# A change to a kernel

A Trainium2 kernel in raw Bass. Each change is traced through the code before it is run; then its result is given, and at the end why.

## The inputs

From the reference program:

~~~python
kernel_name = 'mk_adj_resnorm_d1_adj_r2_b8f45a'
_drawn_inputs = setup_inputs
def setup_inputs(seed: int=0):
    np.random.seed(seed)
    _w = jnp.asarray
    def _rec_inputs():
        import jax
        import jax.numpy as jnp
        _gk = jax.random.key(seed)
        x = -0.0005146 + 1 * jax.random.normal(jax.random.fold_in(_gk, 1), (8, 1024, 128), jnp.float32)
        _w = (1.0 + jnp.arange(1024, dtype=jnp.float32)) ** (-0.5)
        _w = _w / _w.mean()
        _pij = jnp.clip(0.00390625 * _w[:, None] * _w[None, :], 0.0, 1.0)
        _a = jax.random.uniform(jax.random.fold_in(_gk, 2), (8, 1024, 1024)) < _pij
        adj = _a.astype(jnp.int32)
        return (x, adj)
    x, adj = _rec_inputs()
    def _L0_gnn_setup():
        import jax, jax.numpy as jnp
        import numpy as np
        B, N, C, OUT, S = (4, 1024, 128, 128, 25)
        DENSITY = 0.008
        key = jax.random.key(seed)
        kA, kX, kW = jax.random.split(key, 3)
        A = jax.random.bernoulli(kA, DENSITY, (B, N, N)).astype(jnp.int32)
        X = jax.random.normal(kX, (B, N, C), dtype=jnp.float32)
        W = jax.random.normal(kW, (2 * C, OUT), dtype=jnp.float32) * np.float32(1.0 / np.sqrt(2 * C))
        b = jnp.zeros((OUT,), dtype=jnp.float32)
        return {'A': A, 'X': X, 'W': W, 'b': b}
    _L0_gnn_all = _L0_gnn_setup()
    _L0_gnn_in = {k: v for k, v in _L0_gnn_all.items() if k in ('W', 'b')}
    del _L0_gnn_all
    return {'x': x, 'adj': adj, 'L0_gnn_W': _L0_gnn_in['W'], 'L0_gnn_b': _L0_gnn_in['b']}
def setup_inputs(seed=0):
    import zlib
    import numpy as np
    out = dict(_drawn_inputs(seed))
    spreads = {'L0_gnn_b': (0.0, 0.1)}
    factors = {}
    for name, (base, spread) in spreads.items():
        noise = np.random.default_rng([zlib.crc32(name.encode()), seed]).standard_normal(out[name].shape)
        drawn = base * np.exp(spread * noise) if base else spread * noise
        out[name] = jnp.asarray(drawn.astype(out[name].dtype))
    for name, factor in factors.items():
        out[name] = (out[name] * factor).astype(out[name].dtype)
    return out
~~~

## The kernel

This version passes the check below. Parts that the changes do not touch are left out, as marked.

~~~python
from contextlib import ExitStack
import numpy as np
import concourse.bass as bass
from concourse import mybir
ALU = mybir.AluOpType
ACT = mybir.ActivationFunctionType
AX = mybir.AxisListType
F32 = mybir.dt.float32
F16 = mybir.dt.float16
BF16 = mybir.dt.bfloat16
I32 = mybir.dt.int32
U32 = mybir.dt.uint32
P = 128
B, N, C = 8, 1024, 128
S = 25
T = N // P
EPS = 1e-5
BIG = 3.0e38
BITS = 8
G = N // BITS
GB = P // BITS
PK = GB + 1
CLS = S + 2
TABLE = N + 1
FULL = 10
HALF = 4
QUARTER = S - FULL - HALF
N_HALF, N_QUARTER = HALF // 2, -(-QUARTER // 4)
SLOTS = [FULL + N_HALF + N_QUARTER, 7, 5, 4, 3, 3, 2, 1]
PAIR = {1: 2, 5: 6}
SWAPPED = list(PAIR.values())
GATHERS = [SLOTS[t] - (t in SWAPPED) for t in range(T)]
FIRST = [sum(GATHERS[:t]) for t in range(T + 1)]
LIMIT = [2.0 * N] * CLS
# ... lines 35 to 39 left out
V0 = 32
V1 = 8
NV = V0 + (T - 1) * V1
ORDER = list(range(2, T)) + [1]
GROUP = {}
# ... lines 45 to 49 left out
NG = GROUP[0] + S
EARLY, LATE = [1, 2, 3], [4, 5, 6, 7]
LAST = [[0, 1, 2], [3], [4], [5], [6, 7]]
def sort_groups(n):
    return [(0, 1, 1), (4, 8, 2), (1, 4, 3)] if isinstance(n, int) and n == 0 else [(0, 4, 2), (4, 8, 3)]
SPARE = 5
NF = N_HALF + N_QUARTER
FOLD = NV
def column(t, k):
    return V0 + V1 * (t - 1) + k
CONST = {}
# ... lines 61 to 65 left out
NCONST = _at
# ... lines 67 to 69 left out
    def put(name, a):
        c[:, CONST[name][0]:CONST[name][1]] = a
# ... lines 72 to 87 left out
def gnn_kernel(nc, x, x_t, table, adj_t, w, bias, const, out):
    with ExitStack() as ctx:
        def sb(name, shape, dt):
            return ctx.enter_context(nc.sbuf_tensor(name, shape, dt))
        def bank(name):
            return ctx.enter_context(nc.psum_tensor(name, [P, 512], F32))
        def sem(name):
            return ctx.enter_context(nc.semaphore(name))
# ... lines 96 to 98 left out
        before = sb("before", [P, P], BF16)
# ... lines 100 to 116 left out
        above = sb("above", [P, T, CLS], BF16)
# ... lines 118 to 127 left out
        floor = sb("floor", [P, B, T], F32)
# ... lines 129 to 132 left out
        tops = sb("tops", [P, GROUP[0] + V0], F32)
# ... lines 134 to 138 left out
        near = sb("near", [P, NV + NF], F32)
        index = sb("index", [P, 2, NV + NF], U32)
        rows = sb("rows", [P, FIRST[T], C], F32)
        head = sb("head", [P, 7, C], F32)
        agg = sb("agg", [P, T, C], F32)
# ... lines 144 to 150 left out
        mean_var = sb("mean_var", [P, T, 2], F32)
        std = sb("std", [P, T], F32)
        inv_std = sb("inv_std", [P, T], F32)
        shift = sb("shift", [P, T], F32)
# ... lines 155 to 158 left out
        sp_agg = sb("sp_agg", [P, 2, T, C], F32)
        banks = [bank(f"bank{i}") for i in range(8)]
        PER = [3, 3, 2]
        def bits_ps(i):
            return banks[i][:, 0:PER[i] * T * PK].rearrange("p (t j k) -> p t j k", t=PER[i], k=PK)
# ... lines 164 to 176 left out
        s_class = sem("classes_made")
# ... lines 178 to 186 left out
        s_index = sem("index_made")
# ... lines 188 to 190 left out
        s_agg = sem("agg_made")
# ... lines 192 to 206 left out
        s_std = sem("std_made")
        s_inv = sem("inverse_std_made")
# ... lines 209 to 211 left out
        s_sprows = sem("spare_rows_gathered")
        s_spfree = sem("spare_rows_free")
        s_step = sem("vector_steps")
        def wait(eng, s, value):
            if not isinstance(value, int) or value > 0:
                eng.wait_ge(s, value)
        block = ctx.enter_context(nc.Block())
        @block.sync
        def _(sp):
            def load_adj(n):
                for q in range(4):
                    wait(sp, s_mask, 4 * (n - 1) + q + 1)
                    sp.dma_start(raw[:, 2 * q:2 * q + 2, :],
                                 adj_t[bass.ds(n, 1), 2 * q * P:(2 * q + 2) * P, :]
                                 .rearrange("a (j p) i -> p (a j) i", p=P)).then_inc(s_raw[q], 16)
            def load_x(n):
                wait(sp, s_self, 2 * n)
                sp.dma_start(xt_in[:, :], x_t[bass.ds(n, 1), :, :].rearrange("a c i -> c (a i)")).then_inc(s_xt, 16)
                wait(sp, s_z, 2 * n)
                sp.dma_start(x_in[:, :, :], x[bass.ds(n, 1), :, :].rearrange("a (t p) c -> p (a t) c", p=P)).then_inc(s_x, 16)
            load_adj(0)
            load_adj(1)
# ... lines 234 to 245 left out
        def _(pool):
            def gather(dst, idx, done):
                pool.indirect_dma_start(dst, None, table, bass.IndirectOffsetOnAxis(ap=idx, axis=0)).then_inc(done, 16)
            def spare(n):
                flag = pool.value_load(spare_flag[0:1, bass.ds(n, 1)], min_val=0, max_val=CLS)
                with pool.If(flag > 0):
                    with pool.Fori(0, T):
                        pool.wait_ge(s_spidx, 1)
                        pool.sem_clear(s_spidx)
                        for k in range(S):
                            if k % SPARE == 0 and k > 0:
                                pool.wait_ge(s_spfree, 1)
                                pool.sem_clear(s_spfree)
                            gather(sp_rows[:, k % SPARE, :], sp_index[:, k:k + 1], s_sprows)
            def gathers(n, side):
                first = isinstance(n, int) and n == 0
                pool.wait_ge(s_index, 1 if first else 2 * n + 2)
                spare(n)
                for t in range(T):
# ... lines 265 to 267 left out
                    if first and t == 1:
                        pool.wait_ge(s_index, 2)
                    columns = (list(range(FULL)) + list(range(FOLD, FOLD + NF)) if t == 0 else
                               [column(t, k) for k in range(GATHERS[t])])
# ... lines 272 to 274 left out
            while a < N:
# ... lines 276 to 280 left out
                a = b
            ins.then_inc(s_count, 1)
            gathers(0, 0)
            gathers(1, 1)
# ... lines 285 to 366 left out
            def out_tiles(h):
                return [(t, out_ps[h][:, (t % 4) * C:(t % 4 + 1) * C]) for t in range(4 * h, 4 * h + 4)]
# ... lines 369 to 377 left out
            def linear_agg(n, h):
                pe.wait_ge(s_aggt, 2 * n + h + 1)
                for t, dst in out_tiles(h):
                    last = nc.tensor.matmul(dst, agg_t[:, t * P:(t + 1) * P], w_agg[:, :], start=False,
                                            stop=(t % 4 == 3))
                last.then_inc(s_lin, 1)
            def step(n, side, first=False, late=False):
                newest = B - 1 if late else n + 2
                if not late:
                    pack_bits(n + 2)
                if not first:
                    for h in range(2):
                        linear_self(n - 1, h, newest)
                if not late:
                    rank_nodes(n + 2)
                if not first:
                    for h in range(2):
                        turn_agg(n - 1, 1 - side, h, newest)
                if not late:
                    spread_rank(n + 2)
                if not first:
                    for h in range(2):
                        linear_agg(n - 1, h)
                if not late:
                    sort_keys(n + 2)
# ... lines 403 to 423 left out
        def _(act):
            def copy_bits(n):
                act.wait_ge(s_packed, n + 1)
                wait(act, s_sorted, 3 * n)
                for i in range(3):
                    nc.scalar.copy(bits[:, 3 * i:3 * i + PER[i], :, :], bits_ps(i)).then_inc(s_bits, 1)
            def copy_ranks(n, side):
                act.wait_ge(s_row_ps, n + 1)
                wait(act, s_permt, T * (n - 1))
                for h in range(2):
                    ins = nc.scalar.copy(rank_row[:, side, h * 512:(h + 1) * 512], banks[h][:, :])
                ins.then_inc(s_row, 1)
# ... lines 436 to 443 left out
            def high_part(n, a=0, b=T, group=0):
                act.wait_ge(s_agg, n + 1 + group)
                wait(act, s_turned, 2 * n)
                nc.scalar.copy(part[:, 0, a:b, :], agg[:, a:b, :]).then_inc(s_hi, 1)
            def middle_part(n, a=0, b=T, group=0):
                act.wait_ge(s_rest, n + 1 + group)
                nc.scalar.copy(part[:, 1, a:b, :], rest[:, a:b, :]).then_inc(s_mid, 1)
            def transpose_perm(n, side, tiles):
                act.wait_ge(s_row, n + 1)
                wait(act, s_turned, 2 * (n - 1))
                for t in tiles:
                    wait(act, s_permt, T * n + t - 1)
                    nc.scalar.activation(distance[:, t % 2, :], rank_row[:, side, :],
                                         ACT.Abs, bias=cst[:, CONST["minus_node"][0] + t:CONST["minus_node"][0] + t + 1]
                                         ).then_inc(s_distance, 1)
                    act.wait_ge(s_distance, T * n + t + 1)
                    nc.scalar.activation(perm_t[:, side, t, :], distance[:, t % 2, :],
                                         ACT.Relu, bias=1.0, scale=-1.0).then_inc(s_permt, 1)
            def copy_turned(n, h):
                act.wait_ge(s_turned, 2 * n + h + 1)
                wait(act, s_lin, 2 * (n - 1) + h + 1)
                nc.scalar.copy(agg_t[:, h * 512:(h + 1) * 512], aggt_ps[h][:, :]).then_inc(s_aggt, 1)
            def root(n, h):
                act.wait_ge(s_var, 2 * n + h + 1)
                nc.scalar.activation(std[:, 4 * h:4 * h + 4], mean_var[:, 4 * h:4 * h + 4, 1], ACT.Sqrt,
                                     bias=eps[:, 0:1]).then_inc(s_std, 1)
            def normalise(n, h):
                act.wait_ge(s_inv, 2 * n + h + 1)
                wait(act, s_out[h], 16 * n)
                for t in range(4 * h, 4 * h + 4):
                    ins = nc.scalar.activation(y[:, t, :], z[:, t, :], ACT.Identity, bias=shift[:, t:t + 1],
                                               scale=inv_std[:, t:t + 1])
                ins.then_inc(s_y, 1)
                act.wait_ge(s_y, 2 * n + h + 1)
                act.dma_start(out[bass.ds(n, 1), h * 512:(h + 1) * 512, :].rearrange("a (t p) c -> p (a t) c", p=P),
                              y[:, 4 * h:4 * h + 4, :]).then_inc(s_out[h], 16)
            def step(n, side, first=False, late=False):
                if not first:
                    high_part(n - 1)
                if not late:
                    copy_bits(n + 2)
                if not first:
                    middle_part(n - 1)
                if not (isinstance(n, int) and n < 2):
                    for h in range(2):
                        normalise(n - 2, h)
                if not late:
                    transpose_perm(n, side, range(0, 3))
                if not first:
                    copy_turned(n - 1, 0)
                if not late:
                    transpose_perm(n, side, range(3, 5))
                if not first:
                    copy_turned(n - 1, 1)
                if not late:
                    transpose_perm(n, side, range(5, T))
                if not late:
                    copy_ranks(n + 2, side)
                if not first:
                    for h in range(2):
                        root(n - 1, h)
                if not late:
                    copy_keys(n + 2)
# ... lines 507 to 533 left out
        def _(v):
            def const_of(name):
                return cst[:, CONST[name][0]:CONST[name][1]]
            class Steps:
                def __init__(self):
                    self.done = 0
                def __call__(self, ins):
                    ins.then_inc(s_step, 1)
                    self.done += 1
                    return self.done
                def settle(self, upto=None):
                    v.wait_ge(s_step, self.done if upto is None else upto)
                def end(self):
                    self.settle()
                    v.sem_clear(s_step)
            v.wait_ge(s_const, 16)
            setup = Steps()
            for dst, name in ((pack, "pack"), (before, "before"), (base, "base"), (power, "power")):
# ... lines 552 to 559 left out
            def reduce_slots(dst, src):
                return v.tensor_reduce(dst, src.rearrange("p k c -> p c k"), AX.X, ALU.max)
            def top_eights(step, src, left, dst, rounds, others=()):
                others = list(others)
                for r in range(rounds):
                    for half in range(1 if r == rounds - 1 else 2):
                        if half == 0:
                            made = step(v.max(out=dst[:, 8 * r:8 * r + 8], in_=src))
                        else:
                            made = step(v.match_replace(out=left, in_to_replace=dst[:, 8 * r:8 * r + 8], in_values=src,
                                                        imm_value=0.0))
                            src = left
                        if others:
                            step.settle(made - 1)
                            step(others.pop(0)())
                        step.settle(made)
                assert not others
            def expand(step, a, b):
                m = b - a
                step(v.tensor_copy(tops_i[:, a:b], tops[:, a:b]))
                step.settle()
                step(v.tensor_scalar(tops_8[:, a:b], tops_i[:, a:b], BITS - 3, (2 * G - 1) * BITS,
                                     ALU.logical_shift_right, ALU.bitwise_and))
                step(v.tensor_tensor(set_bits[:, a:b, :], tops_i[:, a:b].unsqueeze(2).to_broadcast([P, m, BITS]),
                                     power[:, :].unsqueeze(1).to_broadcast([P, m, BITS]), ALU.bitwise_and))
                step.settle(step.done - 1)
                step(v.tensor_tensor(numbered[:, a:b, :], tops_8[:, a:b].unsqueeze(2).to_broadcast([P, m, BITS]),
                                     const_of("bit").unsqueeze(1).to_broadcast([P, m, BITS]), ALU.subtract))
                step.settle()
                step(v.scalar_tensor_tensor(out=found[:, a:b, :], in0=set_bits[:, a:b, :], scalar=0.0,
                                            in1=numbered[:, a:b, :], op0=ALU.not_equal, op1=ALU.mult))
                step.settle()
# ... lines 592 to 595 left out
            flags = [v.alloc_register(f"spare_flag_{side}") for side in range(2)]
            def load_flag(n, side):
                v.reg_mov(flags[side], v.value_load(spare_flag[0:1, bass.ds(n, 1)], min_val=0, max_val=CLS))
            def broken_limit(side):
                return v.snap(flags[side], min_val=0, max_val=CLS) > 0
            def spare(n, side):
                with v.If(broken_limit(side)):
                    with v.Fori(0, T) as t:
                        before = v.snap(spare_tiles, min_val=0, max_val=B * T - 1)
                        v.reg_add(spare_tiles, spare_tiles, 1)
                        step = Steps()
                        step(v.tensor_copy(sp_keys[:, :], keys[:, bass.ds(t, 1), :].rearrange("p a g -> p (a g)")))
                        step.settle()
                        top_eights(step, sp_keys[:, :], keys_left[:, :], tops[:, GROUP[0]:], V0 // 8)
                        expand(step, GROUP[0], NG)
                        top_eights(step, flat_0, flat_0, near, V0 // 8)
                        step(v.tensor_scalar(sp_index[:, :], near[:, 0:V0],
                                             const_of("offset")[:, bass.ds(n, 1)], None, ALU.add))
                        step.end()
                        v.sem_inc(s_spidx, 1)
                        step = Steps()
                        for i in range(S // SPARE):
                            v.wait_ge(s_sprows, before * (16 * S) + 16 * SPARE * (i + 1))
                            step(reduce_slots(head[:, i, :], sp_rows[:, :, :]))
                            step.settle()
                            if i < S // SPARE - 1:
                                v.sem_inc(s_spfree, 1)
                        step(v.tensor_reduce(sp_agg[:, side, bass.ds(t, 1), :].rearrange("p a c -> p (a c)"),
                                             head[:, 0:S // SPARE, :].rearrange("p k c -> p c k"), AX.X, ALU.max))
                        step.end()
            def make_mask(n):
                wait(v, s_packed, n)
                for q in range(4):
                    v.wait_ge(s_raw[q], 16 * (n + 1))
                    v.tensor_scalar(mask[:, 2 * q:2 * q + 2, :], raw[:, 2 * q:2 * q + 2, :], 0.0, None,
                                    ALU.not_equal).then_inc(s_mask, 1)
            def classify(n):
                step = Steps()
                v.wait_ge(s_bits, 3 * (n + 1))
                step(v.tensor_reduce(degree[:, :], bits[:, :, :, GB], AX.X, ALU.add))
                step.settle()
                step(v.tensor_scalar(cls[:, :], degree[:, :], float(CLS - 1), None, ALU.min))
                step.settle()
                a = cls[:, :].unsqueeze(2).to_broadcast([P, T, CLS])
                b = const_of("classes").unsqueeze(1).to_broadcast([P, T, CLS])
                step(v.tensor_tensor(same[:, :, :], a, b, ALU.is_equal))
                step(v.tensor_tensor(above[:, :, :], a, b, ALU.is_gt))
                step.end()
                v.sem_inc(s_class, 1)
                wait(v, s_sorted, 3 * n)
                v.scalar_tensor_tensor(out=high[:, :, :].rearrange("p t (j k) -> p t j k", k=GB),
                                       in0=bits[:, :, :, 0:GB], scalar=0.0,
                                       in1=base[:, :].rearrange("p (j k) -> p j k", k=GB).unsqueeze(1).to_broadcast([P, T, T, GB]),
                                       op0=ALU.is_gt, op1=ALU.mult).then_inc(s_high, 1)
            def make_perm(n):
                step = Steps()
                v.wait_ge(s_ranked, n + 1)
                step(v.tensor_tensor(picked[:, :, :], rank_ps[:, :, :], same[:, :, :], ALU.mult))
                v.tensor_copy(n_above[:, :], above_ps).then_inc(s_above, 1)
                step.settle()
                step(v.tensor_reduce(rank[:, :], picked[:, :, :], AX.X, ALU.add))
                step.settle()
                v.tensor_copy(rank16[:, :], rank[:, :]).then_inc(s_rank, 1)
                pieces = ((0, P), (P, N)) if isinstance(n, int) and n == 0 else ((0, N),)
                for a, b in pieces:
                    for t in range(T):
                        ins = v.tensor_scalar(perm[:, t, a:b], count[:, a:b], rank[:, t:t + 1], None, ALU.is_equal)
                        if t < T - 1:
                            step(ins)
                    ins.then_inc(s_perm, 2 // len(pieces))
                step.end()
            def check_limits(step, n):
                v.wait_ge(s_above, n + 1)
                a = step(v.tensor_tensor(broken[:, :], n_above[:, :], const_of("limit"), ALU.is_gt))
                step(v.tensor_scalar(floor[:, bass.ds(n, 1), :].rearrange("p a t -> p (a t)"), const_of("node"),
                                     n_above[:, S:S + 1], -BIG, ALU.is_lt, ALU.mult))
                step.settle(a)
                step(v.tensor_reduce(n_broken[:, :], broken[:, :], AX.X, ALU.add))
                step.settle()
                step(v.tensor_copy(spare_flag[:, bass.ds(n, 1)], n_broken[:, :]))
                step(v.tensor_scalar(low[:, bass.ds(n, 1)], n_broken[:, :], 0.0, -BIG, ALU.is_gt, ALU.mult))
# ... lines 677 to 680 left out
            def head_groups(step, others):
                top_eights(step, keys[:, 0, :], keys_left[:, :], tops[:, GROUP[0]:], V0 // 8, others)
            def head_nodes(step, others):
                top_eights(step, flat_0, flat_0, near, V0 // 8, others)
            def fold(step):
                a, h = FULL, P // 2
                step(v.tensor_copy(near[0:h, FOLD:FOLD + N_HALF], near[0:h, a:a + HALF:2]))
                step(v.tensor_copy(near[h:P, FOLD:FOLD + N_HALF], near[0:h, a + 1:a + HALF:2]))
                a, h = FULL + HALF, P // 4
                for s in range(4):
                    k = (QUARTER - s + 3) // 4
                    c0 = FOLD + N_HALF
                    step(v.tensor_copy(near[s * h:(s + 1) * h, c0:c0 + k], near[0:h, a + s:a + QUARTER:4]))
                    if k < N_QUARTER:
                        step(v.tensor_copy(near[s * h:(s + 1) * h, c0 + k:c0 + N_QUARTER], near[0:h, a:a + 1]))
            def share(step):
                h = P // 2
                for t, u in PAIR.items():
                    a, b = column(t, SLOTS[t] - 1), column(u, SLOTS[u] - 1)
                    step(v.tensor_copy(near[h:P, a:a + 1], near[h:P, b:b + 1]))
            def to_index(step, n, side, a, b):
                step(v.tensor_scalar(index[:, side, a:b], near[:, a:b], const_of("offset")[:, bass.ds(n, 1)], None, ALU.add))
            def best_groups(n):
                step = Steps()
                v.wait_ge(s_keys, 3 * (n + 1))
                check_limits(step, n)
                head_groups(step, groups_of)
                step.end()
            def expand_groups():
                step = Steps()
                expand(step, 0, NG)
                step.end()
            def make_index(n, side):
                step = Steps()
                head_nodes(step, nodes_of)
                fold(step)
                share(step)
                step.settle()
                to_index(step, n, side, 0, NV + NF)
                step.end()
                v.sem_inc(s_index, 2)
                spare(n, side)
                v.sem_inc(s_extract, 1)
            def first_head_index():
                step = Steps()
                check_limits(step, 0)
                v.wait_ge(s_keys, 1)
                head_groups(step, ())
                expand(step, GROUP[0], NG)
                head_nodes(step, ())
                fold(step)
                step.settle()
                for a, b in ((0, FULL), (FOLD, FOLD + NF)):
                    to_index(step, 0, 0, a, b)
                step.end()
                v.sem_inc(s_index, 1)
                load_flag(0, 0)
            def first_other_index():
                v.wait_ge(s_keys, 3)
                step = Steps()
                for work in groups_of:
                    step(work())
                    step.settle()
                expand(step, 0, GROUP[0])
                for work in nodes_of:
                    step(work())
                step.settle()
                share(step)
                step.settle()
                to_index(step, 0, 0, V0, NV)
                step.end()
                v.sem_inc(s_index, 1)
                spare(0, 0)
                v.sem_inc(s_extract, 1)
            def transpose_perm(n, side):
                v.wait_ge(s_row, n + 1)
                v.wait_ge(s_turned, 2 * (n - 1))
                for t in range(T):
                    ins = v.tensor_scalar(perm_t[:, side, t, :], rank_row[:, side, :],
                                          const_of("node")[:, t:t + 1], None, ALU.is_equal)
                ins.then_inc(s_permt_late, 1)
            def reduce_head(n):
                step = Steps()
                wait(v, s_lo, n)
                v.wait_ge(s_rows[0], 16 * SLOTS[0] * (n + 1))
                r0, r1, r2 = FULL, FULL + N_HALF, SLOTS[0]
                step(reduce_slots(head[:, 0, :], rows[:, 0:r0, :]))
                step(reduce_slots(head[:, 1, :], rows[:, r0:r1, :]))
                step(reduce_slots(head[:, 3, :], rows[:, r1:r2, :]))
                step.settle()
                v.sem_inc(s_free[0], 1)
                step(v.tensor_copy(head[0:64, 2, :], head[64:128, 1, :]))
                for s in range(1, 4):
                    step(v.tensor_copy(head[0:32, 3 + s, :], head[32 * s:32 * s + 32, 3, :]))
                step.settle()
                step(v.tensor_copy(agg[64:128, 0, :], head[64:128, 0, :]))
                step(reduce_slots(agg[32:64, 0, :], head[32:64, 0:3, :]))
                step(reduce_slots(agg[0:32, 0, :], head[0:32, :, :]))
                step.end()
            def reduce_tiles(n, tiles):
                step = Steps()
                halves = []
                for t in tiles:
                    v.wait_ge(s_rows[t], 16 * GATHERS[t] * (n + 1))
                    own = SLOTS[t] - (t in PAIR or t in SWAPPED)
                    src = rows[:, FIRST[t]:FIRST[t] + own, :]
                    if own == 1:
                        made = step(v.tensor_copy(agg[:, t, :], src[:, 0, :]))
                    else:
                        made = step(reduce_slots(agg[:, t, :], src))
                    if own < SLOTS[t]:
                        halves.append((t, made))
                for t, made in halves:
                    first, a = (t, 0) if t in PAIR else ([u for u in PAIR if PAIR[u] == t][0], P // 2)
                    step.settle(made)
                    step(v.tensor_tensor(agg[a:a + P // 2, t, :], agg[a:a + P // 2, t, :],
                                         rows[a:a + P // 2, FIRST[first] + SLOTS[first] - 1, :], ALU.max))
                step.end()
                for t in tiles:
                    v.sem_inc(s_free[t], 1)
            def finish_agg(n, side, a=0, b=T):
                step = Steps()
                with v.If(broken_limit(side)):
                    v.tensor_tensor(agg[:, a:b, :], agg[:, a:b, :], sp_agg[:, side, a:b, :], ALU.max).then_inc(s_step, 1)
                    v.wait_ge(s_step, 1)
                    for t in range(a, b):
                        v.tensor_scalar(agg[:, t, :], agg[:, t, :], floor[:, bass.ds(n, 1), t], None,
                                        ALU.max).then_inc(s_step, 1)
                with v.Else():
                    v.sem_inc(s_step, 1 + b - a)
                step.done += 1 + b - a
                step.end()
                v.sem_inc(s_agg, 1)
            def split_rest(n, a=0, b=T, group=0):
                v.wait_ge(s_hi, n + 1 + group)
                step = Steps()
                pieces = [(low[:, bass.ds(n, 1)], max(a, 1), b)]
                if a == 0:
                    pieces.insert(0, (floor[:, bass.ds(n, 1), 0], 0, 1))
                for scalar, i, j in pieces:
                    ins = v.scalar_tensor_tensor(out=rest[:, i:j, :], in0=agg[:, i:j, :], scalar=scalar,
                                                 in1=part[:, 0, i:j, :], op0=ALU.max, op1=ALU.subtract)
                    if j < b:
                        step(ins)
                ins.then_inc(s_rest, 1)
                if a == 0:
                    step.end()
            def split_low(n, a=0, b=T, group=0):
                v.wait_ge(s_mid, n + 1 + group)
                v.tensor_tensor(part[:, 2, a:b, :], rest[:, a:b, :], part[:, 1, a:b, :], ALU.subtract).then_inc(s_lo, 1)
            def layer_norm(n, h):
                step = Steps()
                tiles = range(4 * h, 4 * h + 4)
                v.wait_ge(s_x, 16 * (n + 1))
                v.wait_ge(s_lin, 2 * n + h + 1)
                wait(v, s_y, 2 * (n - 1) + h + 1)
                v.scalar_tensor_tensor(out=z[:, 4 * h:4 * h + 4, :], in0=out_ps[h][:, :].rearrange("p (t c) -> p t c", c=C),
                                       scalar=0.0, in1=x_in[:, 4 * h:4 * h + 4, :],
                                       op0=ALU.max, op1=ALU.add).then_inc(s_z, 1)
                v.wait_ge(s_z, 2 * n + h + 1)
                for t in tiles:
                    step(v.bn_stats(stats[:, t, :], z[:, t, :]))
                step.settle()
                for t in tiles:
                    ins = v.bn_aggr(mean_var[:, t, :], stats[:, t, :])
                    if t < tiles[-1]:
                        step(ins)
                ins.then_inc(s_var, 1)
                step.end()
            def invert(n, h):
                step = Steps()
                v.wait_ge(s_std, 2 * n + h + 1)
                step(v.reciprocal(inv_std[:, 4 * h:4 * h + 4], std[:, 4 * h:4 * h + 4]))
                step.end()
                v.scalar_tensor_tensor(out=shift[:, 4 * h:4 * h + 4], in0=mean_var[:, 4 * h:4 * h + 4, 0], scalar=-1.0,
                                       in1=inv_std[:, 4 * h:4 * h + 4], op0=ALU.mult, op1=ALU.mult).then_inc(s_inv, 1)
            def step_of(n, side, first=False, late=False, last=False):
                if not late:
                    make_mask(n + 2)
                if not first:
                    reduce_tiles(n - 1, LATE)
                    finish_agg(n - 1, 1 - side)
                if not last:
                    best_groups(n + 1)
                if first:
                    load_flag(n + 1, 1 - side)
                    expand_groups()
                    make_index(n + 1, 1 - side)
                    reduce_head(n)
                else:
                    split_rest(n - 1)
                if not late:
                    classify(n + 2)
                if not first:
                    split_low(n - 1)
                if not (first or last):
                    expand_groups()
                if not late:
                    make_perm(n + 2)
                if not (first or last):
                    load_flag(n + 1, 1 - side)
                    make_index(n + 1, 1 - side)
                if not first:
                    reduce_head(n)
                if late:
                    transpose_perm(n, side)
                if not first:
                    layer_norm(n - 1, 0)
                reduce_tiles(n, EARLY[:2])
                if not first:
                    layer_norm(n - 1, 1)
                    for h in range(2):
                        invert(n - 1, h)
                if not last:
                    reduce_tiles(n, EARLY[2:])
            make_mask(0)
            classify(0)
            make_perm(0)
            first_head_index()
            make_mask(1)
            first_other_index()
            classify(1)
            make_perm(1)
            step_of(0, 0, first=True)
            step_of(1, 1)
            with v.Fori(1, B // 2 - 1) as pair:
                for side in range(2):
                    step_of(2 * pair + side, side)
            step_of(B - 2, 0, late=True)
            step_of(B - 1, 1, late=True, last=True)
            for g, tiles in enumerate(LAST):
                a, b = tiles[0], tiles[-1] + 1
                if g > 0:
                    reduce_tiles(B - 1, tiles)
                finish_agg(B - 1, 1, a, b)
                split_rest(B - 1, a, b, g)
                split_low(B - 1, a, b, g)
            for h in range(2):
                layer_norm(B - 1, h)
                invert(B - 1, h)
_INS = ["x", "x_t", "table", "adj_t", "w", "bias", "const"]
def kernel(x, adj, L0_gnn_W, L0_gnn_b):
    import concourse.bacc as _bacc
    from concourse.bass_utils import run_bass_kernel_spmd as _run
    x = np.ascontiguousarray(x)
    arrays = {
        "x": x,
        "x_t": np.ascontiguousarray(x.transpose(0, 2, 1)),
        "table": np.concatenate([np.zeros((B, 1, C), x.dtype), x[:, ::-1]], axis=1).reshape(B * TABLE, C),
        "adj_t": np.ascontiguousarray(np.asarray(adj).transpose(0, 2, 1)),
        "w": np.ascontiguousarray(L0_gnn_W),
        "bias": np.tile(np.asarray(L0_gnn_b).reshape(1, C), (1, 4)),
        "const": constants(),
    }
    nc = _bacc.Bacc("TRN2", target_bir_lowering=False, num_devices=1)
    args = [nc.dram_tensor(f"in_{k}", arrays[k].shape, mybir.dt.from_np(arrays[k].dtype), kind="ExternalInput").ap()
            for k in _INS]
    out = nc.dram_tensor("out_0", (B, N, C), F32, kind="ExternalOutput").ap()
    gnn_kernel(nc, *args, out)
    r = _run(nc, [{f"in_{k}": arrays[k] for k in _INS}], core_ids=[0])
    return r.results[0]["out_0"]
~~~

## The check

Each version is built for the chip and then run in the instruction-level simulator with its race detector on. The run must end, and the outputs must be finite and agree with the reference within bounds. A version can fail by a data race, a semaphore race, a deadlock, NaN or inf, wrong values, a read of memory that it has not written, or a refusal by the build. The simulator fills memory that was never written with NaN and refuses most reads of bytes that still belong to an earlier tile. The race detector takes semaphore waits and drains, with what follows from them, as order. Queue order serves between TensorE's matmuls and transposes, except in the row-tile case below; on another engine it does not order a compute instruction's write after an earlier compute instruction's read, whatever the distance. It also counts as data races, when nothing orders them, two engines on one PSUM bank and 32-partition quadrant, reads included; two matmuls from different row tiles of one tiling mode into one bank and quadrant; and two Pool instructions in which different Q7 cores both read or both write the same 16 partitions, the cores being counted from each operand's start partition. A wait on an engine's compute instruction covers its earlier compute instructions. Most reads of SBUF or PSUM bytes last written under another tensor's name are refused, padding included.

## Change 1, to the kernel above

~~~diff
--- before.py
+++ after.py
@@ -212,6 +212,7 @@
         s_sprows = sem("spare_rows_gathered")
         s_spfree = sem("spare_rows_free")
         s_step = sem("vector_steps")
+        s_spare_step = sem("vector_steps_of_the_spare_path")
         def wait(eng, s, value):
             if not isinstance(value, int) or value > 0:
                 eng.wait_ge(s, value)
@@ -535,17 +536,17 @@
             def const_of(name):
                 return cst[:, CONST[name][0]:CONST[name][1]]
             class Steps:
-                def __init__(self):
-                    self.done = 0
+                def __init__(self, semaphore=s_step):
+                    self.done, self.semaphore = 0, semaphore
                 def __call__(self, ins):
-                    ins.then_inc(s_step, 1)
+                    ins.then_inc(self.semaphore, 1)
                     self.done += 1
                     return self.done
                 def settle(self, upto=None):
-                    v.wait_ge(s_step, self.done if upto is None else upto)
+                    v.wait_ge(self.semaphore, self.done if upto is None else upto)
                 def end(self):
                     self.settle()
-                    v.sem_clear(s_step)
+                    v.sem_clear(self.semaphore)
             v.wait_ge(s_const, 16)
             setup = Steps()
             for dst, name in ((pack, "pack"), (before, "before"), (base, "base"), (power, "power")):
@@ -576,6 +577,7 @@
                 assert not others
             def expand(step, a, b):
                 m = b - a
+                step.settle()
                 step(v.tensor_copy(tops_i[:, a:b], tops[:, a:b]))
                 step.settle()
                 step(v.tensor_scalar(tops_8[:, a:b], tops_i[:, a:b], BITS - 3, (2 * G - 1) * BITS,
@@ -603,7 +605,7 @@
                     with v.Fori(0, T) as t:
                         before = v.snap(spare_tiles, min_val=0, max_val=B * T - 1)
                         v.reg_add(spare_tiles, spare_tiles, 1)
-                        step = Steps()
+                        step = Steps(s_spare_step)
                         step(v.tensor_copy(sp_keys[:, :], keys[:, bass.ds(t, 1), :].rearrange("p a g -> p (a g)")))
                         step.settle()
                         top_eights(step, sp_keys[:, :], keys_left[:, :], tops[:, GROUP[0]:], V0 // 8)
@@ -613,7 +615,7 @@
                                              const_of("offset")[:, bass.ds(n, 1)], None, ALU.add))
                         step.end()
                         v.sem_inc(s_spidx, 1)
-                        step = Steps()
+                        step = Steps(s_spare_step)
                         for i in range(S // SPARE):
                             v.wait_ge(s_sprows, before * (16 * S) + 16 * SPARE * (i + 1))
                             step(reduce_slots(head[:, i, :], sp_rows[:, :, :]))
@@ -629,8 +631,7 @@
                     v.wait_ge(s_raw[q], 16 * (n + 1))
                     v.tensor_scalar(mask[:, 2 * q:2 * q + 2, :], raw[:, 2 * q:2 * q + 2, :], 0.0, None,
                                     ALU.not_equal).then_inc(s_mask, 1)
-            def classify(n):
-                step = Steps()
+            def classify(step, n):
                 v.wait_ge(s_bits, 3 * (n + 1))
                 step(v.tensor_reduce(degree[:, :], bits[:, :, :, GB], AX.X, ALU.add))
                 step.settle()
@@ -639,16 +640,13 @@
                 a = cls[:, :].unsqueeze(2).to_broadcast([P, T, CLS])
                 b = const_of("classes").unsqueeze(1).to_broadcast([P, T, CLS])
                 step(v.tensor_tensor(same[:, :, :], a, b, ALU.is_equal))
-                step(v.tensor_tensor(above[:, :, :], a, b, ALU.is_gt))
-                step.end()
-                v.sem_inc(s_class, 1)
+                v.tensor_tensor(above[:, :, :], a, b, ALU.is_gt).then_inc(s_class, 1)
                 wait(v, s_sorted, 3 * n)
                 v.scalar_tensor_tensor(out=high[:, :, :].rearrange("p t (j k) -> p t j k", k=GB),
                                        in0=bits[:, :, :, 0:GB], scalar=0.0,
                                        in1=base[:, :].rearrange("p (j k) -> p j k", k=GB).unsqueeze(1).to_broadcast([P, T, T, GB]),
                                        op0=ALU.is_gt, op1=ALU.mult).then_inc(s_high, 1)
-            def make_perm(n):
-                step = Steps()
+            def make_perm(step, n):
                 v.wait_ge(s_ranked, n + 1)
                 step(v.tensor_tensor(picked[:, :, :], rank_ps[:, :, :], same[:, :, :], ALU.mult))
                 v.tensor_copy(n_above[:, :], above_ps).then_inc(s_above, 1)
@@ -660,10 +658,7 @@
                 for a, b in pieces:
                     for t in range(T):
                         ins = v.tensor_scalar(perm[:, t, a:b], count[:, a:b], rank[:, t:t + 1], None, ALU.is_equal)
-                        if t < T - 1:
-                            step(ins)
                     ins.then_inc(s_perm, 2 // len(pieces))
-                step.end()
             def check_limits(step, n):
                 v.wait_ge(s_above, n + 1)
                 a = step(v.tensor_tensor(broken[:, :], n_above[:, :], const_of("limit"), ALU.is_gt))
@@ -698,31 +693,21 @@
                 for t, u in PAIR.items():
                     a, b = column(t, SLOTS[t] - 1), column(u, SLOTS[u] - 1)
                     step(v.tensor_copy(near[h:P, a:a + 1], near[h:P, b:b + 1]))
-            def to_index(step, n, side, a, b):
-                step(v.tensor_scalar(index[:, side, a:b], near[:, a:b], const_of("offset")[:, bass.ds(n, 1)], None, ALU.add))
-            def best_groups(n):
-                step = Steps()
+            def to_index(n, side, a, b):
+                return v.tensor_scalar(index[:, side, a:b], near[:, a:b], const_of("offset")[:, bass.ds(n, 1)], None, ALU.add)
+            def best_groups(step, n):
                 v.wait_ge(s_keys, 3 * (n + 1))
                 check_limits(step, n)
                 head_groups(step, groups_of)
-                step.end()
-            def expand_groups():
-                step = Steps()
-                expand(step, 0, NG)
-                step.end()
-            def make_index(n, side):
-                step = Steps()
+            def make_index(step, n, side):
                 head_nodes(step, nodes_of)
                 fold(step)
                 share(step)
                 step.settle()
-                to_index(step, n, side, 0, NV + NF)
-                step.end()
-                v.sem_inc(s_index, 2)
+                to_index(n, side, 0, NV + NF).then_inc(s_index, 2)
                 spare(n, side)
                 v.sem_inc(s_extract, 1)
-            def first_head_index():
-                step = Steps()
+            def first_head_index(step):
                 check_limits(step, 0)
                 v.wait_ge(s_keys, 1)
                 head_groups(step, ())
@@ -730,14 +715,11 @@
                 head_nodes(step, ())
                 fold(step)
                 step.settle()
-                for a, b in ((0, FULL), (FOLD, FOLD + NF)):
-                    to_index(step, 0, 0, a, b)
-                step.end()
-                v.sem_inc(s_index, 1)
+                to_index(0, 0, 0, FULL)
+                to_index(0, 0, FOLD, FOLD + NF).then_inc(s_index, 1)
                 load_flag(0, 0)
-            def first_other_index():
+            def first_other_index(step):
                 v.wait_ge(s_keys, 3)
-                step = Steps()
                 for work in groups_of:
                     step(work())
                     step.settle()
@@ -747,9 +729,7 @@
                 step.settle()
                 share(step)
                 step.settle()
-                to_index(step, 0, 0, V0, NV)
-                step.end()
-                v.sem_inc(s_index, 1)
+                to_index(0, 0, V0, NV).then_inc(s_index, 1)
                 spare(0, 0)
                 v.sem_inc(s_extract, 1)
             def transpose_perm(n, side):
@@ -759,8 +739,7 @@
                     ins = v.tensor_scalar(perm_t[:, side, t, :], rank_row[:, side, :],
                                           const_of("node")[:, t:t + 1], None, ALU.is_equal)
                 ins.then_inc(s_permt_late, 1)
-            def reduce_head(n):
-                step = Steps()
+            def reduce_head(step, n):
                 wait(v, s_lo, n)
                 v.wait_ge(s_rows[0], 16 * SLOTS[0] * (n + 1))
                 r0, r1, r2 = FULL, FULL + N_HALF, SLOTS[0]
@@ -776,9 +755,7 @@
                 step(v.tensor_copy(agg[64:128, 0, :], head[64:128, 0, :]))
                 step(reduce_slots(agg[32:64, 0, :], head[32:64, 0:3, :]))
                 step(reduce_slots(agg[0:32, 0, :], head[0:32, :, :]))
-                step.end()
-            def reduce_tiles(n, tiles):
-                step = Steps()
+            def reduce_tiles(step, n, tiles):
                 halves = []
                 for t in tiles:
                     v.wait_ge(s_rows[t], 16 * GATHERS[t] * (n + 1))
@@ -795,41 +772,36 @@
                     step.settle(made)
                     step(v.tensor_tensor(agg[a:a + P // 2, t, :], agg[a:a + P // 2, t, :],
                                          rows[a:a + P // 2, FIRST[first] + SLOTS[first] - 1, :], ALU.max))
-                step.end()
+            def free_rows(step, tiles):
+                step.settle()
                 for t in tiles:
                     v.sem_inc(s_free[t], 1)
-            def finish_agg(n, side, a=0, b=T):
-                step = Steps()
+            def finish_agg(step, n, side, a=0, b=T):
                 with v.If(broken_limit(side)):
-                    v.tensor_tensor(agg[:, a:b, :], agg[:, a:b, :], sp_agg[:, side, a:b, :], ALU.max).then_inc(s_step, 1)
-                    v.wait_ge(s_step, 1)
+                    step.settle()
+                    spare_step = Steps(s_spare_step)
+                    spare_step(v.tensor_tensor(agg[:, a:b, :], agg[:, a:b, :], sp_agg[:, side, a:b, :], ALU.max))
+                    spare_step.settle()
                     for t in range(a, b):
-                        v.tensor_scalar(agg[:, t, :], agg[:, t, :], floor[:, bass.ds(n, 1), t], None,
-                                        ALU.max).then_inc(s_step, 1)
+                        spare_step(v.tensor_scalar(agg[:, t, :], agg[:, t, :], floor[:, bass.ds(n, 1), t], None, ALU.max))
+                    spare_step.end()
+                    v.sem_inc(s_agg, 1)
                 with v.Else():
-                    v.sem_inc(s_step, 1 + b - a)
-                step.done += 1 + b - a
-                step.end()
-                v.sem_inc(s_agg, 1)
+                    step.settle()
+                    v.sem_inc(s_agg, 1)
             def split_rest(n, a=0, b=T, group=0):
                 v.wait_ge(s_hi, n + 1 + group)
-                step = Steps()
                 pieces = [(low[:, bass.ds(n, 1)], max(a, 1), b)]
                 if a == 0:
                     pieces.insert(0, (floor[:, bass.ds(n, 1), 0], 0, 1))
                 for scalar, i, j in pieces:
                     ins = v.scalar_tensor_tensor(out=rest[:, i:j, :], in0=agg[:, i:j, :], scalar=scalar,
                                                  in1=part[:, 0, i:j, :], op0=ALU.max, op1=ALU.subtract)
-                    if j < b:
-                        step(ins)
                 ins.then_inc(s_rest, 1)
-                if a == 0:
-                    step.end()
             def split_low(n, a=0, b=T, group=0):
                 v.wait_ge(s_mid, n + 1 + group)
                 v.tensor_tensor(part[:, 2, a:b, :], rest[:, a:b, :], part[:, 1, a:b, :], ALU.subtract).then_inc(s_lo, 1)
-            def layer_norm(n, h):
-                step = Steps()
+            def layer_norm(step, n, h):
                 tiles = range(4 * h, 4 * h + 4)
                 v.wait_ge(s_x, 16 * (n + 1))
                 v.wait_ge(s_lin, 2 * n + h + 1)
@@ -843,64 +815,69 @@
                 step.settle()
                 for t in tiles:
                     ins = v.bn_aggr(mean_var[:, t, :], stats[:, t, :])
-                    if t < tiles[-1]:
-                        step(ins)
                 ins.then_inc(s_var, 1)
-                step.end()
-            def invert(n, h):
+            def invert(step, n, halves):
+                for h in halves:
+                    v.wait_ge(s_std, 2 * n + h + 1)
+                    step(v.reciprocal(inv_std[:, 4 * h:4 * h + 4], std[:, 4 * h:4 * h + 4]))
+                step.settle()
+                for h in halves:
+                    v.scalar_tensor_tensor(out=shift[:, 4 * h:4 * h + 4], in0=mean_var[:, 4 * h:4 * h + 4, 0], scalar=-1.0,
+                                           in1=inv_std[:, 4 * h:4 * h + 4], op0=ALU.mult, op1=ALU.mult).then_inc(s_inv, 1)
+            def step_of(n, side, first=False, late=False, last=False):
                 step = Steps()
-                v.wait_ge(s_std, 2 * n + h + 1)
-                step(v.reciprocal(inv_std[:, 4 * h:4 * h + 4], std[:, 4 * h:4 * h + 4]))
-                step.end()
-                v.scalar_tensor_tensor(out=shift[:, 4 * h:4 * h + 4], in0=mean_var[:, 4 * h:4 * h + 4, 0], scalar=-1.0,
-                                       in1=inv_std[:, 4 * h:4 * h + 4], op0=ALU.mult, op1=ALU.mult).then_inc(s_inv, 1)
-            def step_of(n, side, first=False, late=False, last=False):
                 if not late:
                     make_mask(n + 2)
                 if not first:
-                    reduce_tiles(n - 1, LATE)
-                    finish_agg(n - 1, 1 - side)
+                    reduce_tiles(step, n - 1, LATE)
+                    finish_agg(step, n - 1, 1 - side)
+                    free_rows(step, LATE)
                 if not last:
-                    best_groups(n + 1)
-                if first:
-                    load_flag(n + 1, 1 - side)
-                    expand_groups()
-                    make_index(n + 1, 1 - side)
-                    reduce_head(n)
-                else:
+                    best_groups(step, n + 1)
+                    if first:
+                        load_flag(n + 1, 1 - side)
+                        expand(step, 0, NG)
+                        make_index(step, n + 1, 1 - side)
+                        reduce_head(step, n)
+                if not first:
                     split_rest(n - 1)
                 if not late:
-                    classify(n + 2)
+                    classify(step, n + 2)
                 if not first:
                     split_low(n - 1)
-                if not (first or last):
-                    expand_groups()
-                if not late:
-                    make_perm(n + 2)
-                if not (first or last):
-                    load_flag(n + 1, 1 - side)
-                    make_index(n + 1, 1 - side)
-                if not first:
-                    reduce_head(n)
+                    if not last:
+                        expand(step, 0, NG)
+                if not late:
+                    make_perm(step, n + 2)
+                if not first:
+                    if not last:
+                        load_flag(n + 1, 1 - side)
+                        make_index(step, n + 1, 1 - side)
+                    reduce_head(step, n)
                 if late:
                     transpose_perm(n, side)
                 if not first:
-                    layer_norm(n - 1, 0)
-                reduce_tiles(n, EARLY[:2])
-                if not first:
-                    layer_norm(n - 1, 1)
-                    for h in range(2):
-                        invert(n - 1, h)
+                    layer_norm(step, n - 1, 0)
+                reduce_tiles(step, n, EARLY[:2])
+                if not first:
+                    layer_norm(step, n - 1, 1)
+                free_rows(step, EARLY[:2])
+                if not first:
+                    invert(step, n - 1, range(2))
                 if not last:
-                    reduce_tiles(n, EARLY[2:])
+                    reduce_tiles(step, n, EARLY[2:])
+                    free_rows(step, EARLY[2:])
+                step.end()
+            step = Steps()
             make_mask(0)
-            classify(0)
-            make_perm(0)
-            first_head_index()
+            classify(step, 0)
+            make_perm(step, 0)
+            first_head_index(step)
             make_mask(1)
-            first_other_index()
-            classify(1)
-            make_perm(1)
+            first_other_index(step)
+            classify(step, 1)
+            make_perm(step, 1)
+            step.end()
             step_of(0, 0, first=True)
             step_of(1, 1)
             with v.Fori(1, B // 2 - 1) as pair:
@@ -908,16 +885,18 @@
                     step_of(2 * pair + side, side)
             step_of(B - 2, 0, late=True)
             step_of(B - 1, 1, late=True, last=True)
+            step = Steps()
             for g, tiles in enumerate(LAST):
                 a, b = tiles[0], tiles[-1] + 1
                 if g > 0:
-                    reduce_tiles(B - 1, tiles)
-                finish_agg(B - 1, 1, a, b)
+                    reduce_tiles(step, B - 1, tiles)
+                finish_agg(step, B - 1, 1, a, b)
                 split_rest(B - 1, a, b, g)
                 split_low(B - 1, a, b, g)
             for h in range(2):
-                layer_norm(B - 1, h)
-                invert(B - 1, h)
+                layer_norm(step, B - 1, h)
+                invert(step, B - 1, [h])
+            step.end()
 _INS = ["x", "x_t", "table", "adj_t", "w", "bias", "const"]
 def kernel(x, adj, L0_gnn_W, L0_gnn_b):
     import concourse.bacc as _bacc
~~~

### Trace

1. Hunks in order. (a) Adds `s_spare_step`. (b) `Steps` takes a semaphore, default `s_step`. (c) `expand` opens with `step.settle()`. (d, e) `spare` counts on `s_spare_step`. (f) `classify` takes the caller's `step`; `above` carries `s_class`. (g) `make_perm` loses its step counts on `perm` and its `end`. (h) `to_index` carries `s_index`; `best_groups`, `make_index`, `first_head_index` and `first_other_index` lose their `end`. (i) `reduce_head` and `reduce_tiles` lose their `end`; `s_free` moves to `free_rows`. (j) `finish_agg` settles in both branches and uses `s_spare_step` inside the If. (k) `split_rest` loses its steps. (l) `layer_norm` loses its `end`; `invert` handles several halves. (m) `step_of`, the setup and the tail each keep one `Steps`, ended once.

2. Counting and clearing of `s_step`. Can a count differ from the number of increments? Every counted step outside an If is on `step`. Inside `spare` and the taken branch of `finish_agg` the counts go to another semaphore, and that one is cleared there. Both branches of `finish_agg` only wait on `step`. So the Python count is the same whichever branch runs. `step.end()` waits for all of them, then clears, and the next `Steps` starts at 0, in the `Fori` body as well. In the tail, group 0 calls `settle` with done 0, a wait for 0. The old `make_index` issued that too, through `step.settle(made - 1)` with made 1. No wait is left unmet.

3. `classify`, then `make_perm`. `picked` reads `same`, and the `end` between is gone; is that read ordered? `above` follows `same` on the engine and increments `s_class`. `make_perm` opens with `v.wait_ge(s_ranked, n + 1)`. `rank_nodes` is left out; `above` is announced by `s_class` alone, before and after. A wait on `above` covers `same`. `cls` and `degree` keep their settles.

4. `make_perm`. `picked` is settled before the reduce, and `rank` before `rank16` and `perm`. Graph 0 makes two pieces with one increment each on `s_perm`, others one of 2; each sits on the last of eight writes and covers the other seven. The next write of `rank` comes after another `picked` settle, whose instruction follows the old `perm` reads. That closes the write after read.

5. `check_limits` and `best_groups`. `settle(a)` uses the cumulative number, so it waits for `broken` itself. `spare_flag` is stepped before the maxima, whose settles cover it before `load_flag`. With `others`, `top_eights` leaves its last other work unsettled, since it settles only `made`. Would `expand` then read an unfinished `tops`? Its new first line `step.settle()` waits for that work.

6. `make_index`. `found` is settled at the end of `expand`, so `head_nodes` is ordered. `fold` and `share` are unchanged and are settled before `to_index`. The instruction now adds 2 to `s_index`; graph 0 adds 1 and 1, so Pool's `2 * n + 2` holds. In `first_head_index` the second `to_index` carries the increment and covers the first. `load_flag(0, 0)` follows the settle ahead of them.
   `v.sem_inc(s_extract, 1)` may now fire with `to_index` in flight. What could that release? `copy_keys` is left out; every read of `keys` is settled at the head of `expand` or inside `spare`. The pending instruction reads `near` and writes `index`, used by v and by Pool behind `s_index`.
   Overwriting `index` of a side at n + 1 comes after the `s_rows` waits for n - 1 in `reduce_head(n - 1)` and the two `reduce_tiles` calls.

7. `spare`. It writes `tops` and `near` after `to_index` reads `near`. The first settle on `s_spare_step` is for a copy issued after `to_index`, so it covers that read before `near` is rewritten. `head` was last read in an earlier, ended step.

8. `reduce_head`. `wait(v, s_lo, n)` puts the `agg` writes after `split_rest` and `split_low` of n - 1, and through `s_hi` after the ScalarE read. The two settles between the `head` stages remain. Its `agg` writes are covered by `step.end()` before the next `finish_agg`.

9. `reduce_tiles` and `free_rows`. Paired tiles settle `made` before the second maximum. `free_rows` settles everything before `s_free`. For LATE it now follows `finish_agg`, and for tiles 1 and 2 it follows `layer_norm(n - 1, 1)`. Could Pool be stalled in a circle? `layer_norm` waits on `s_x`, `s_lin` and `s_y`, which come through the sync DMA, PE and ACT for older graphs, none needing the rows of graph n + 1. No cycle. The tail frees nothing, and no gather follows it.

10. `finish_agg` and `split_rest`. `step.settle()` precedes `s_agg` in each branch, and the taken branch also ends `spare_step`. In the tail, group 0 rests on the last `step.end()`, while the later groups settle their own reductions. `split_rest` waits on `s_hi`, which follows `s_agg`. Its last piece increments `s_rest` and covers the `floor` piece. `split_low` waits on `s_mid`, after `s_rest`. Old reads of `rest` lie behind the `s_lo` wait of step 8.

11. `layer_norm` and `invert`. `bn_stats` is settled; the last `bn_aggr` carries `s_var`. The next overwrite of `stats` follows later settles. `invert` waits for `s_std` 2n + 1 and 2n + 2, settles, then writes both shifts. ACT's `step` calls `root` for both halves before any `normalise` needing these, so waiting for both is safe. `inv_std` and `shift` are free because both `layer_norm` calls waited on `s_y`. The tail keeps one half at a time, which suits any interleaving in ACT's left-out tail.

12. The branches of `step_of`. For `first`, `best_groups`, `load_flag`, `expand`, `make_index`, `reduce_head` come in the old order. For n = 1 to 5, `expand` sits after `split_low` and `make_index` after `make_perm`. For the late n = 6, `expand` and `make_index(7)` still run, since the guard is `last`; n = 7 skips them. The same work is issued. No operand changes engine or memory, and no buffer is added.

13. Weighing. No fault followed from any step. The riskiest new access is the read of `same` in `make_perm` with no wait on `s_step`; `v.wait_ge(s_ranked, n + 1)`, behind `s_class`, closes it. Next is `s_extract` with `to_index` in flight, closed by the settle that opens `expand`. What remains open is the left-out PE and ACT lines. The forecast is that the version passes.

Verdict before the run: it passes the check (chance of passing: 88 in 100).

### Result

The version passed the check.

## Why change 1 passed

A near version failed with a data race:

~~~text
RaceCondition: Single-core race (core 0)
READ(tops) without proper synchronization with prior op WRITE(tops) which is DVE instruction #136, but this READ is only synchronized with DVE instructions through #135.
Prior Instruction I-4028 : DVE Max wait:S[vector_steps]>=17 out=[dt.float32@tops_set+18:[[58, 128], [1, 8]]] in=[dt.float32@keys_set+128:[[1024, 128], [1, 128]]]  update:S[vector_steps]++1
Current Instruction I-4040 : DVE TensorCopy out=[dt.int32@tops_i_set:[[51, 128], [1, 51]]] in=[dt.float32@tops_set:[[58, 128], [1, 51]]]  update:S[vector_steps]++1
~~~

From that version to this one:

~~~diff
--- before.py
+++ after.py
@@ -578,4 +578,5 @@
             def expand(step, a, b):
                 m = b - a
+                step.settle()
                 step(v.tensor_copy(tops_i[:, a:b], tops[:, a:b]))
                 step.settle()
~~~

The riskiest place is the seam between `best_groups` and `expand`. In `top_eights` each pass of the inner loop steps its own instruction as `made`, then, while `others` lasts, one work from it after `step.settle(made - 1)`, and then calls `step.settle(made)`. When a work is popped in the final round, it is therefore not waited for inside `top_eights`. Before the change, the `step.end()` closing `best_groups` waited for it. The change removes that `end` and opens `expand` with `step.settle()`, which waits on the full count.

The near version differs only by lacking that line. Its message names the pair: I-4028, a `Max` from `keys_set+128` into 8 columns at `tops_set+18`, is DVE #136; I-4040, the first `TensorCopy` of `expand`, reads 51 columns from `tops_set` and is synchronized only through #135. Columns 18 to 25 lie inside 0 to 50.

The deciding rule is that a Vector read of bytes an earlier Vector instruction wrote needs a wait covering that write or an explicit drain between the two. The message applies it, and the Trainium skill's VectorE page agrees: the DRAIN does not make a same-engine read-after-write safe, and stale data was measured on trn2. Other removed waits are replaced by increments on the final instruction or a later `settle`, such as `above` carrying `s_class`.

The trace in hindsight. The forecast was right. Step 5 decided it: it saw that `top_eights` "settles only `made`" and that the new `step.settle()` closes the read of `tops`. The near run's #135 and #136 match that reading. Step 6 has one false count: it says "the two `reduce_tiles` calls", but three cover a graph's tiles, with `EARLY[:2]`, `EARLY[2:]` and `LATE`, all before that side of `index` is rewritten. Steps 3 and 6 leaned on left-out lines of `rank_nodes` and `copy_keys`; the pass settles those doubts for the simulator only.

To carry over. When per-phase waits are merged into one running count, find helpers that return with their last instruction unsettled, and check that the next reader of its output waits for that instruction and not just an earlier one.
